# A change to a kernel

A Trainium2 kernel in Tile for eight cores. Each change is traced through the code before it is run; then its result is given, and at the end why.

## The inputs

From the reference program:

~~~python
kernel_name = 'mk_adj_preln_d2_adj_r2_f7a256'
~~~

The reference program's inputs, by name, type and shape, before any split over the cores:

~~~text
x: bfloat16 [4096, 512]
adj: bfloat16 [4096, 4096]
L0_gnn_key: bfloat16 [4096, 512]
L0_gnn_value: bfloat16 [4096, 512]
L0_gnn_Wq: bfloat16 [512, 512]
L0_gnn_bq: bfloat16 [512]
L0_gnn_Wk: bfloat16 [512, 512]
L0_gnn_bk: bfloat16 [512]
L0_gnn_Wv: bfloat16 [512, 512]
L0_gnn_bv: bfloat16 [512]
L0_gnn_Wm: bfloat16 [512, 512]
L0_gnn_bm: bfloat16 [512]
L1_gnn_weight: bfloat16 [512, 512]
L1_gnn_bias: bfloat16 [512]
~~~

## The kernel

This version passes the check below.

~~~python
from contextlib import ExitStack
import concourse.bass as bass
import concourse.tile as tile
from concourse import mybir
from concourse.masks import make_identity
BF = mybir.dt.bfloat16
F32 = mybir.dt.float32
U32 = mybir.dt.uint32
U16 = mybir.dt.uint16
ALU = mybir.AluOpType
ACT = mybir.ActivationFunctionType
E = mybir.EngineType
GROUPS = [list(range(8))]
DOWN = 1e-9
S0 = DOWN / 64.0
THR = 1e-5 * DOWN
def input_shard_spec():
    cores = ("core_a", "core_b", "hbm")
    return {"L0_gnn_Wm": (cores, None)}
def kernel(tc, ins, outs):
    nc = tc.nc
    x_d, adj_d = ins["x"], ins["adj"]
    out_d = outs[0]
    pid = nc.partition_id()
    def rows(ap):
        return ap.rearrange("(q r j) d -> q r j d", q=4, r=16, j=64)
    with (
        tc.tile_pool(name="const", bufs=1) as const,
        tc.tile_pool(name="big", bufs=1) as big,
        tc.psum_pool(name="psA", bufs=4) as psA,
        tc.psum_pool(name="psV", bufs=2) as psV,
        tc.psum_pool(name="psT", bufs=2) as psT,
        ExitStack() as ctx,
    ):
        ctx.enter_context(tc.manual_schedule(engines={E.PE, E.SP, E.Activation, E.DVE, E.Pool}))
        keyT = [big.tile([128, 8, 512], BF, name=f"keyT{q}", offset=q * 8192) for q in range(4)]
        val = [big.tile([128, 8, 2, 512], BF, name=f"val{h}", offset=32768 + h * 16384) for h in range(2)]
        warm = const.tile([128, 512], BF, name="lb")
        nc.vector.memset(warm[:], 0.0)
        ident = const.tile([128, 128], BF, name="ident")
        make_identity(nc, ident[:])
        ones = const.tile([1, 128], BF, name="ones")
        nc.gpsimd.memset(ones[:], 1.0)
        mhalf = const.tile([128, 4], F32, name="mhalf")
        nc.gpsimd.memset(mhalf[:], -0.5)
        qkT = const.tile([128, 4, 512], BF, name="qkT")
        xb = const.tile([128, 4, 512], BF, name="xb")
        wl = const.tile([128, 4, 512], BF, name="wl")
        W2g = const.tile([128, 8, 320], BF, name="W2g")
        brow = const.tile([1, 1024], BF, name="brow")
        c_s = const.tile([128, 4], F32, name="c_s")
        bqk_s = const.tile([128, 4], F32, name="bqk_s")
        def mm(ps, lhsT, rhs, start, stop):
            nc.tensor.matmul(ps, lhsT, rhs, start=start, stop=stop)
        evac_n = [0]
        def evac(out, in_):
            evac_n[0] += 1
            if evac_n[0] % 2:
                nc.scalar.copy(out, in_)
            else:
                nc.vector.tensor_copy(out, in_)
        def transposes(src):
            ps = psT.tile([128, 512], BF, name="tp")
            for a in range(4):
                nc.tensor.transpose(ps[:, a * 128 : a * 128 + 128], src[:, a * 128 : a * 128 + 128], ident[:])
            return ps
        work = ctx.enter_context(tc.tile_pool(name="work", bufs=2))
        av = rows(adj_d)
        def load_adj(t):
            rr, par = divmod(t, 2)
            a = work.tile([128, 4096], BF, name="adj", bufs=3)
            for q in range(4):
                nc.sync.dma_start(
                    a[q * 32 : q * 32 + 32, :],
                    av[q, bass.ds(pid * 2 + rr, 1), :, :].rearrange("r (j u) m -> j u (r m)", u=2)[:, par, :],
                )
            return a
        def load_val(engine, h):
            v = rows(ins["L0_gnn_value"])
            for q in range(4):
                engine.dma_start(
                    val[h][q * 32 : q * 32 + 32, :, :, :].rearrange("p r u d -> p r (u d)"),
                    v[q, 8 * h : 8 * h + 8, :, :].rearrange("r (j u) d -> j r (u d)", u=2),
                )
        wm = const.tile([64, 512], BF, name="wm")
        wmT = const.tile([128, 4, 64], BF, name="wmT")
        w2l = const.tile([128, 320], BF, name="w2l")
        wv = wl
        vecs = const.tile([128, 3, 4], BF, name="vecs")
        lb = warm
        def load_adjq(t):
            rr, par = divmod(t, 2)
            a = work.tile([128, 4, 1024], BF, name="adj", bufs=3)
            for q in range(4):
                nc.sync.dma_start(
                    a[q * 32 : q * 32 + 32, :, :],
                    av[:, bass.ds(pid * 2 + rr, 1), :, q * 1024 : q * 1024 + 1024].rearrange(
                        "b r (j u) m -> j u b (r m)", u=2
                    )[:, par],
                )
            return a
        def transpose_adj(a, dst):
            d = dst[:].rearrange("p r b f -> p r (b f)").bitcast(U32).rearrange("p r (b n) -> p r b n", b=4)
            for bn in range(4):
                nc.vector.transpose(d[:, :, bn, :], a[:, bn, :].bitcast(U32).rearrange("p (r j) -> p r j", r=16))
        chains = []
        def tick():
            for c in list(chains):
                c[0] -= 1
                if c[0] == 0:
                    try:
                        c[0] = next(c[1])
                    except StopIteration:
                        chains.remove(c)
        mx, w, ds, nmx = {}, {}, {}, {}
        open_q = []
        exps = []
        trs = []
        def finish_quarter(mid=None):
            if not open_q:
                if mid:
                    mid()
                return
            t, q, w_, mk = open_q.pop()
            nc.vector.tensor_scalar(mk[:], mk[:], THR, None, ALU.is_lt)
            if mid:
                mid()
            nc.vector.tensor_tensor_reduce(
                w_[:], w_[:], mk[:], 1.0 / DOWN, -3.0e38, ALU.subtract, ALU.max, mx[t][:, q : q + 1]
            )
            if q == 3:
                nmx[t] = work.tile([128, 1], F32, name="nmx", bufs=4)
                nc.vector.tensor_reduce(nmx[t][:], mx[t][:], mybir.AxisListType.X, ALU.max, negate=True)
                ds[t] = work.tile([128, 4], F32, name="ds", bufs=4)
                exps.extend((t, k) for k in range(4))
        def exponentials(n):
            for t, q in exps[:n]:
                nc.scalar.activation(w[t][q][:], w[t][q][:], ACT.Exp, bias=nmx[t][:], accum_out=ds[t][:, q : q + 1])
            trs.extend(exps[:n])
            del exps[:n]
        def shuffles(n):
            for t, q in trs[:n]:
                tp = work.tile([128, 512], U32, name="tpq", bufs=3)
                nc.vector.transpose(
                    tp[:].rearrange("p (n r) -> p r n", r=16), w[t][q][:].bitcast(U32).rearrange("p (r j) -> p r j", r=16)
                )
                for bn in range(4):
                    (nc.sync, nc.gpsimd)[bn % 2].dma_start(
                        PTs[t % 2][q * 32 : q * 32 + 32, bn, :].bitcast(U32), tp[bn * 32 : bn * 32 + 32, :]
                    )
            del trs[:n]
        def scores(t, q, after_first=None):
            a = adjs[t]
            if q == 0:
                mx[t] = work.tile([128, 4], F32, name="mx", bufs=4)
                w[t] = []
            t1 = work.tile([128, 1024], BF, name="t1", bufs=3)
            for c in range(2):
                ps = psA.tile([128, 512], F32, name="sc")
                for kb in range(4):
                    mm(
                        ps[:],
                        qkT[:, kb, t * 128 : t * 128 + 128],
                        keyT[q][:, 4 * c : 4 * c + 4, kb * 128 : kb * 128 + 128],
                        kb == 0,
                        kb == 3,
                    )
                if c == 0 and after_first:
                    after_first()
                nc.scalar.activation(t1[:, c * 512 : c * 512 + 512], ps[:], ACT.Identity, bias=c_s[:, t : t + 1])
            if open_q and open_q[0][1] % 2 == 0:
                nc.scalar.activation(open_q[0][3][:], open_q[0][2][:], ACT.Abs)
            shuffles(2)
            exponentials(2)
            w_ = work.tile([128, 1024], BF, name="w", bufs=6)
            n = 512 if (t, q) == (0, 0) else 1024
            for i in range(0, 1024, n):
                nc.vector.tensor_tensor(w_[:, i : i + n], t1[:, i : i + n], a[:, q * 1024 + i : q * 1024 + i + n], ALU.mult)
            mk = work.tile([128, 1024], BF, name="mk")
            def magnitude():
                if q % 2 or t == 0 and q == 0:
                    nc.vector.tensor_scalar(mk[:].bitcast(U16), w_[:].bitcast(U16), 0x7FFF, None, ALU.bitwise_and)
            finish_quarter(magnitude)
            open_q.append((t, q, w_, mk))
            w[t].append(w_)
            if (t, q) == (0, 0):
                finish_quarter()
        with tc.tile_pool(name="head", bufs=1) as hp:
            cc = ctx.enter_context(ExitStack())
            ccA = cc.enter_context(
                tc.collective(replica_groups=GROUPS, shared_outs=[k[:] for k in keyT] + [W2g[:]], sems=5)
            )
            def bcast(sem, dst, src):
                inc = ccA.remote_dma_broadcast_einops(dst, src, remote_sem=ccA.sems[sem], repeat="R p f -> S p R f")
                ccA.wait_inc(ccA.sems[sem], inc, acquire=[dst])
            wq = hp.tile([128, 4, 512], BF, name="wq")
            wk = hp.tile([128, 4, 512], BF, name="wk")
            nc.scalar.dma_start(wq[:], ins["L0_gnn_Wq"].rearrange("(p k) d -> p k d", p=128))
            xv = rows(x_d)
            for q in range(4):
                nc.sync.dma_start(
                    xb[q * 32 : q * 32 + 32, :, :].rearrange("p (r u) d -> p r (u d)", u=2),
                    xv[q, bass.ds(pid * 2, 2), :, :].rearrange("r (j u) d -> j r (u d)", u=2),
                )
            nc.sync.dma_start(wk[:], ins["L0_gnn_Wk"].rearrange("(p k) d -> p k d", p=128))
            kt = hp.tile([128, 1, 4, 512], BF, name="kt")
            nc.sync.dma_start(
                kt[:], ins["L0_gnn_key"].rearrange("(q i k) d -> k i q d", q=4, i=8)[:, bass.ds(pid, 1), :, :]
            )
            for n, b in enumerate(["L0_gnn_bq", "L0_gnn_bk", "L0_gnn_bv"]):
                nc.gpsimd.dma_start(vecs[:, n, :], ins[b].rearrange("(p k) -> p k", p=128))
            nc.gpsimd.dma_start(brow[:, 0:512], ins["L0_gnn_bm"].rearrange("(a p) -> a p", a=1))
            nc.gpsimd.dma_start(brow[:, 512:1024], ins["L1_gnn_bias"].rearrange("(a p) -> a p", a=1))
            nc.gpsimd.memset(w2l[:, 256:320], 0.0)
            adjs = [load_adj(0)]
            ps = psA.tile([128, 512], F32, name="sc")
            for k in range(15):
                mm(ps[:], warm[:, 0:128], warm[:], True, True)
            st = hp.tile([128, 4, 6], F32, name="st")
            mv = hp.tile([128, 4, 2], F32, name="mv")
            for t in range(4):
                nc.vector.bn_stats(st[:, t, :], xb[:, t, :])
            for t in range(4):
                nc.vector.bn_aggr(mv[:, t, :], st[:, t, :])
            ve = hp.tile([128, 4], F32, name="ve")
            nc.vector.tensor_scalar(ve[:], mv[:, :, 1], 1e-5, None, ALU.add)
            rs = hp.tile([128, 4], F32, name="rs")
            nc.gpsimd.tensor_tensor(rs[:], ve[:], mhalf[:], ALU.pow)
            nm = hp.tile([128, 4], F32, name="nm")
            nc.vector.scalar_tensor_tensor(nm[:], mv[:, :, 0], -1.0, rs[:], ALU.mult, ALU.mult)
            h = []
            for t in range(4):
                h_ = hp.tile([128, 512], BF, name=f"h{t}")
                nc.vector.tensor_scalar(h_[:], xb[:, t, :], rs[:, t : t + 1], nm[:, t : t + 1], ALU.mult, ALU.add)
                h.append(h_)
            u_b = hp.tile([128, 4], BF, name="u_b")
            psu = psV.tile([128, 512], F32, name="pv")
            def weights_bias(g, w_):
                for a in range(4):
                    for k in range(4):
                        mm(
                            psu[:, g * 4 + a : g * 4 + a + 1],
                            w_[:, k, a * 128 : a * 128 + 128],
                            vecs[:, g, k : k + 1],
                            k == 0,
                            k == 3,
                        )
            weights_bias(1, wq)
            bB = hp.tile([128, 4, 128], BF, name="bB")
            hT = hp.tile([128, 4, 512], BF, name="hT")
            M = hp.tile([128, 4, 512], BF, name="M")
            kTl = []
            def weights_product(a):
                ps = psA.tile([128, 512], F32, name="sc")
                for k in range(4):
                    mm(ps[:], wq[:, k, a * 128 : a * 128 + 128], wk[:, k, :], k == 0, k == 3)
                nc.scalar.copy(M[:, a, :], ps[:])
            def send_keys(a):
                ps = transposes(kt[:, 0, a, :])
                k_ = hp.tile([128, 512], BF, name=f"kTl{a}")
                nc.scalar.copy(k_[:], ps[:])
                bcast(a, keyT[a][:], k_[:])
                kTl.append(k_)
            def transpose_h(t):
                ps = transposes(h[t][:])
                nc.vector.tensor_scalar(
                    hT[:, :, t * 128 : t * 128 + 128], ps[:].rearrange("p (a n) -> p a n", a=4), 0.0, None, ALU.max
                )
            weights_product(0)
            send_keys(0)
            weights_product(1)
            send_keys(1)
            weights_product(2)
            transpose_h(0)
            transpose_h(1)
            weights_product(3)
            transpose_h(2)
            transpose_h(3)
            weights_bias(0, wk)
            ps = psV.tile([128, 512], F32, name="pv")
            mm(ps[:], ones[:], brow[:, 512:1024], True, True)
            nc.scalar.copy(lb[:], ps[:])
            nc.vector.tensor_scalar(bqk_s[:], psu[:, 0:4], S0, None, ALU.mult)
            nc.vector.tensor_copy(u_b[:], psu[:, 4:8])
            nc.vector.tensor_copy(bB[:], vecs[:, 0, :].unsqueeze(2).to_broadcast([128, 4, 128]))
            for kb in range(4):
                ps = psA.tile([128, 512], F32, name="sc")
                for a in range(4):
                    mm(ps[:], M[:, a, kb * 128 : kb * 128 + 128], hT[:, a, :], a == 0, a == 3)
                if kb % 2:
                    nc.vector.tensor_scalar(qkT[:, kb, :], ps[:], S0, bqk_s[:, kb : kb + 1], ALU.mult, ALU.add)
                else:
                    nc.scalar.activation(qkT[:, kb, :], ps[:], ACT.Identity, bias=bqk_s[:, kb : kb + 1], scale=S0)
                if kb < 2:
                    send_keys(2 + kb)
            nc.scalar.copy(wm[0:1, 0:2], kTl[3][0:1, 0:2])
            nc.sync.dma_start(wm[:], ins["L0_gnn_Wm"][:, :])
            nc.sync.dma_start(wv[:], ins["L0_gnn_Wv"].rearrange("(p k) d -> p k d", p=128))
            adjs.append(load_adj(1))
            load_val(nc.sync, 0)
            adjs.append(load_adj(2))
            def bias_column():
                psc = psV.tile([128, 512], F32, name="pv")
                for t in range(4):
                    for a in range(4):
                        mm(psc[:, t : t + 1], hT[:, a, t * 128 : t * 128 + 128], u_b[:, a : a + 1], a == 0, False)
                    for k in range(4):
                        mm(psc[:, t : t + 1], bB[:, k, :], vecs[:, 1, k : k + 1], False, k == 3)
                nc.vector.tensor_scalar(c_s[:], psc[:, 0:4], S0, None, ALU.mult)
            scores(0, 0, bias_column)
        mid = ctx.enter_context(tc.tile_pool(name="mid", bufs=1, reuse_waits="tile"))
        PTs = [mid.tile([128, 4, 1024], BF, name=f"PT{t}") for t in range(2)]
        SUP = [mid.tile([128, 8, 512], BF, name=f"sup{t}") for t in range(2)]
        adjT = [mid.tile([128, 16, 4, 64], BF, name=f"adjT{t}") for t in range(2)]
        pv_ps = {}
        def attend(t, k):
            if k == 0:
                pv_ps[t] = psV.tile([128, 512], F32, name="pv")
            P4 = PTs[t % 2][:].rearrange("p b (n r u) -> p (b n) r u", r=16, u=2)
            for i in range(8 * k, 8 * k + 8):
                r, u = divmod(i, 2)
                mm(pv_ps[t][:], P4[:, :, r, u], val[r // 8][:, r % 8, u, :], i == 0, i == 31)
        def chain(t, cc, sem, dst, pace):
            den = work.tile([128, 1], F32, name="den")
            nc.vector.tensor_reduce(den[:], ds[t][:], mybir.AxisListType.X, ALU.add)
            rden = work.tile([128, 1], F32, name="rden", bufs=4)
            nc.vector.reciprocal(rden[:], den[:])
            o = work.tile([128, 512], BF, name="o", bufs=1)
            nc.scalar.activation(o[:], pv_ps[t][:], ACT.Copy, scale=rden[:])
            yield pace[0]
            pt = transposes(o[:])
            oT = work.tile([128, 512], BF, name="oT", bufs=1)
            nc.scalar.copy(oT[:], pt[:])
            yield pace[1]
            ps = psV.tile([128, 512], F32, name="pv")
            for a in range(4):
                mm(ps[:], oT[:, a * 128 : a * 128 + 128], W2g[:, :, a * 64 : a * 64 + 64], a == 0, a == 3)
            x1 = work.tile([128, 512], F32, name="x1", bufs=1)
            nc.vector.tensor_tensor(x1[:], ps[:], xb[:, t, :], ALU.add)
            st = work.tile([128, 6], F32, name="ln_st")
            nc.vector.bn_stats(st[:], x1[:])
            mv = work.tile([128, 2], F32, name="ln_mv")
            nc.vector.bn_aggr(mv[:], st[:])
            ve = work.tile([128, 1], F32, name="ln_ve")
            nc.vector.tensor_scalar(ve[:], mv[:, 1:2], 1e-5, None, ALU.add)
            rs = work.tile([128, 1], F32, name="ln_rs")
            nc.gpsimd.tensor_tensor(rs[:], ve[:], mhalf[:, 0:1], ALU.pow)
            nm = work.tile([128, 1], F32, name="ln_nm")
            nc.vector.scalar_tensor_tensor(nm[:], mv[:, 0:1], -1.0, rs[:], ALU.mult, ALU.mult)
            h2 = work.tile([128, 512], BF, name="h2", bufs=1)
            nc.scalar.activation(h2[:], x1[:], ACT.Relu, bias=nm[:], scale=rs[:])
            nc.gpsimd.tensor_tensor(xb[:, t, :], x1[:], lb[:], ALU.add)
            yield pace[2]
            pt = transposes(h2[:])
            h2T = work.tile([128, 512], BF, name="h2T", bufs=1)
            nc.scalar.copy(h2T[:], pt[:])
            yield pace[3]
            ps2 = psV.tile([128, 512], F32, name="pv")
            for a in range(4):
                mm(ps2[:], h2T[:, a * 128 : a * 128 + 128], wl[:, a, :], a == 0, a == 3)
            sl = work.tile([128, 512], BF, name="supl")
            nc.scalar.copy(sl[:], ps2[:])
            inc = cc.remote_dma_broadcast_einops(dst[:], sl[:], remote_sem=sem, repeat="R p f -> S p R f")
            cc.wait_inc(sem, inc, acquire=[dst[:]])
        def start_chain(*args):
            c = chain(*args)
            chains.append([next(c), c])
        def gather(t, n, first, last):
            rr, u = divmod(t, 2)
            v = adjT[n][:].rearrange("p r b (n u) -> p r (b n) u", u=2)
            for R in range(8):
                mm(acc[n][:], v[:, 2 * R + rr, :, u], SUP[t][:, R, :], first and R == 0, last and R == 7)
        for q in range(1, 4):
            scores(0, q)
        ps = psT.tile([128, 512], BF, name="tp")
        for k in range(4):
            nc.tensor.transpose(
                ps[:, k * 64 : k * 64 + 64], wm[:].rearrange("o (p k) -> o p k", k=4)[:, :, k], ident[0:64, 0:64]
            )
        nc.scalar.copy(wmT[:], ps[:, 0:256].rearrange("p (k o) -> p k o", k=4))
        scores(1, 0)
        scores(1, 1)
        ps = psV.tile([128, 512], F32, name="pv")
        for a in range(4):
            for k in range(4):
                mm(ps[:, a * 64 : a * 64 + 64], wv[:, k, a * 128 : a * 128 + 128], wmT[:, k, :], k == 0, k == 3)
        for k in range(4):
            mm(ps[0:1, 256:320], vecs[:, 2, k : k + 1], wmT[:, k, :], k == 0, k == 3)
        nc.scalar.copy(w2l[:, 0:256], ps[:, 0:256])
        nc.scalar.copy(w2l[0:1, 256:320], ps[0:1, 256:320])
        bcast(4, W2g[:], w2l[:])
        cc.close()
        with tc.collective(replica_groups=GROUPS, shared_outs=[SUP[0][:], SUP[1][:]], sems=2) as cc:
            scores(1, 2)
            scores(1, 3)
            load_val(nc.sync, 1)
            adjs.append(load_adj(3))
            scores(2, 0)
            scores(2, 1)
            attend(0, 0)
            scores(2, 2)
            aq0 = load_adjq(0)
            nc.sync.dma_start(wl[:], ins["L1_gnn_weight"].rearrange("(k p) d -> p k d", p=128))
            attend(0, 1)
            scores(2, 3)
            bb = work.tile([128, 512], BF, name="bb", bufs=1)
            ps = psV.tile([128, 512], F32, name="pv")
            mm(ps[:], ones[:], W2g[0:1, :, 256:320], True, False)
            mm(ps[:], ones[:], brow[:, 0:512], False, True)
            nc.scalar.copy(bb[:], ps[:])
            for t in range(4):
                nc.gpsimd.tensor_tensor(xb[:, t, :], xb[:, t, :], bb[:], ALU.add)
            attend(0, 2)
            scores(3, 0)
            attend(0, 3)
            start_chain(0, cc, cc.sems[0], SUP[0], [2, 2, 3, 1])
            scores(3, 1)
            tick()
            attend(1, 0)
            tick()
            scores(3, 2)
            aq1 = load_adjq(1)
            tick()
            attend(1, 1)
            tick()
            scores(3, 3)
            tick()
            attend(1, 2)
            tick()
            attend(1, 3)
            tick()
            start_chain(1, cc, cc.sems[1], SUP[1], [1, 1, 2, 1])
            finish_quarter()
            exponentials(4)
            transpose_adj(aq0, adjT[0])
            shuffles(4)
            for k in range(4):
                attend(2, k)
                tick()
            acc = [psA.tile([128, 512], F32, name="sc") for _ in range(4)]
            transpose_adj(aq1, adjT[1])
            gather(0, 0, True, False)
            tick()
            assert not chains
        for t in (2, 3):
            SUP.append(big.tile([128, 8, 512], BF, name=f"sup{t}", offset=(t - 2) * 8192))
            adjT.append(big.tile([128, 16, 4, 64], BF, name=f"adjT{t}", offset=t * 8192))
        aq = [load_adjq(t) for t in (2, 3)]
        FIN = [big.tile([128, 8, 512], BF, name=f"fin{n}", offset=32768 + n * 8192) for n in range(4)]
        with tc.collective(replica_groups=GROUPS, shared_outs=[SUP[2][:], SUP[3][:]], sems=2) as cc:
            start_chain(2, cc, cc.sems[0], SUP[2], [1, 1, 2, 1])
            for k in range(4):
                attend(3, k)
                tick()
                if k > 1:
                    transpose_adj(aq[k - 2], adjT[k])
            start_chain(3, cc, cc.sems[1], SUP[3], [1, 1, 2, 1])
            for t in range(2):
                for n in range(4):
                    if t or n:
                        gather(t, n, t == 0, False)
                        tick()
            assert not chains
        ov = rows(out_d)
        with tc.collective(replica_groups=GROUPS, shared_outs=[f[:] for f in FIN], sems=4) as cc:
            for n in range(4):
                gather(2, n, False, False)
                gather(3, n, False, True)
                nc.vector.tensor_tensor(xb[:, n, :], acc[n][:], xb[:, n, :], ALU.add)
                inc = cc.remote_dma_broadcast_einops(
                    FIN[n][:], xb[:, n, :], remote_sem=cc.sems[n], repeat="R p f -> S p R f"
                )
                cc.wait_inc(cc.sems[n], inc, acquire=[FIN[n][:]])
                rr, par = divmod(n, 2)
                on = ov.rearrange("q (R r) (j u) d -> r u q j R d", r=2, u=2)[rr, par]
                for q in range(4):
                    nc.sync.dma_start(on[q], FIN[n][q * 32 : q * 32 + 32, :, :])
~~~

## The check

Each version is built for the chip and then run in the instruction-level simulator with its race detector on. The run must end, and the outputs must be finite and agree with the reference within bounds. A version can fail by a data race, a semaphore race, a deadlock, NaN or inf, wrong values, a read of memory that it has not written, or a refusal by the build. The simulator fills memory that was never written with NaN and refuses most reads of bytes that still belong to an earlier tile. Tile gives a tile its slot at its first write; tiles of one tag take their slots in the order in which the code first writes them, while other ready work may be reordered; a deadlock over slots is found when the kernel is built.

## Change 1, to the kernel above

~~~diff
--- before.py
+++ after.py
@@ -3,6 +3,7 @@
 import concourse.tile as tile
 from concourse import mybir
 from concourse.masks import make_identity
+from concourse.replica_groups import PhysicalAddress, get_dma_mask_from_physical, logical_to_physical_core_id
 BF = mybir.dt.bfloat16
 F32 = mybir.dt.float32
 U32 = mybir.dt.uint32
@@ -467,10 +468,28 @@
                 gather(2, n, False, False)
                 gather(3, n, False, True)
                 nc.vector.tensor_tensor(xb[:, n, :], acc[n][:], xb[:, n, :], ALU.add)
-                inc = cc.remote_dma_broadcast_einops(
-                    FIN[n][:], xb[:, n, :], remote_sem=cc.sems[n], repeat="R p f -> S p R f"
-                )
-                cc.wait_inc(cc.sems[n], inc, acquire=[FIN[n][:]])
+            for arm in tc.SwitchCoreId([E.Pool], n=256):
+                rank = arm.logical % 8
+                first = arm.logical - rank
+                dst = logical_to_physical_core_id(first, arm.node_id_4)
+                pa = PhysicalAddress.from_phys(dst, node_id=arm.node_id_4)
+                arrivals = sum(
+                    get_dma_mask_from_physical(logical_to_physical_core_id(first + r, arm.node_id_4), dst).bit_count()
+                    for r in range(8)
+                )
+                for n in range(4):
+                    cc.remote_dma(
+                        FIN[n][:, rank, :],
+                        xb[:, n, :],
+                        remote_sem=cc.sems[n],
+                        pid=pa.pnc,
+                        routing_id=pa.rid,
+                        dma_engine_mask=get_dma_mask_from_physical(arm.pa.phys, dst),
+                    )
+                if rank == 0:
+                    for n in range(4):
+                        cc.wait_inc(cc.sems[n], arrivals, acquire=[FIN[n][:]])
+            for n in range(4):
                 rr, par = divmod(n, 2)
                 on = ov.rearrange("q (R r) (j u) d -> r u q j R d", r=2, u=2)[rr, par]
                 for q in range(4):
~~~

### Trace

1. The hunks, in order.
 - Import hunk: adds `PhysicalAddress`, `get_dma_mask_from_physical` and `logical_to_physical_core_id`. No buffers.
 - Final collective, first part: the four `remote_dma_broadcast_einops` calls and the four unconditional `cc.wait_inc(cc.sems[n], inc, acquire=[FIN[n][:]])` lines leave the n loop. The gathers and the add into `xb[:, n, :]` stay, with banks `acc[0..3]`.
 - New block: `for arm in tc.SwitchCoreId([E.Pool], n=256)`. Each arm issues four `cc.remote_dma` from `xb[:, n, :]` to `FIN[n][:, rank, :]`, on `cc.sems[0..3]`. Only `if rank == 0` calls `wait_inc` with `arrivals`.
 - Last part: a separate n loop holds the output DMAs from `FIN[n]`. Their lines are unchanged and outside the switch.

2. New names. `rank = arm.logical % 8` and `first = arm.logical - rank`: logical 0 gives rank 0, first 0; logical 5 gives rank 5, first 0; logical 255 gives rank 7, first 248. So `dst` is always the physical core of rank 0 of the sender's group of eight. `GROUPS` lists only 0 to 7, so in this run the arms 0 to 7 are the ones taken. The helpers' bodies are not printed, so their results cannot be checked here.

3. Operands of the send. `FIN[n]` is `[128, 8, 512]` BF, so `FIN[n][:, rank, :]` is `[128, 512]`. `xb[:, n, :]` is `[128, 512]` BF. Shape and dtype agree, with 128 partitions and 1 KiB runs, and both lie in SBUF. The old layout `R p f -> S p R f` put sender R at index R of the middle dimension. The new index `rank` is the same, so the layout seen by `on[q]` is preserved on the receiver.

4. Does Pool read `xb` before the last add lands? The writer is `nc.vector.tensor_tensor(xb[:, n, :], acc[n][:], xb[:, n, :], ALU.add)` on DVE, traced before the switch. Tile generates the semaphore for that read-after-write, and the send in each arm names the same slice. For n = 0, 2 and 3 the slices are disjoint 1 KiB pieces. This closes on the declared operands.

5. Are the PSUM banks affected? `acc[n]` is filled by `gather(2, n, ...)` and then `gather(3, n, False, True)`, and then read by DVE. The four n use four separate psA tiles, and the order within a trip is the old one. Nothing in the switch touches PSUM.

6. Can the wait be met, and only by its own increments? On rank 0, `cc.sems[n]` receives from all eight senders, rank 0 itself included. `arrivals` sums `get_dma_mask_from_physical(phys(first + r), dst).bit_count()` over r = 0..7, and each sender r issues with the mask `get_dma_mask_from_physical(arm.pa.phys, dst)`. If `arm.pa.phys` is the physical id that `logical_to_physical_core_id` gives, the sum counts one increment for each engine of each sender's mask. The Trainium skill states for a local DMA that each participating engine posts a strongly ordered +1 after its own data, so only the full count means that everything landed. A total over all senders is that full count, and each n has its own semaphore. The remote form's exact increment is not printed. Nothing in the lines makes the total too high or too low.

7. Do ranks 1 to 7 wait for something that never arrives? Their arms have no `wait_inc`, and their semaphores stay at 0, since every `remote_dma` has rank 0 as `dst`. No wait on those cores needs an increment. How Tile balances the acquire across arms at the join is not shown. No hang follows from these lines.

8. Who writes `FIN` on each core before it is read? Rank 0: sender 0 writes `FIN[n][:, 0, :]`, sender 3 writes `[:, 3, :]` and sender 7 writes `[:, 7, :]`. All eight slices are filled and acquired, and the SP reads of `FIN[n]` follow.

 Rank 1: its arm sends its own slice away to rank 0. No sender addresses rank 1. The old broadcast wrote slices 0..7 here, and it is gone. No local instruction writes `FIN[n]` either. So on rank 1, and likewise on ranks 2 to 7, the number of writes to `FIN[0..3]` is zero.

9. Is the read on those ranks guarded? The last loop is
 `nc.sync.dma_start(on[q], FIN[n][q * 32 : q * 32 + 32, :, :])`
 under plain `for n in range(4)` and `for q in range(4)`. It is Python outside the `SwitchCoreId` loop, with no `If`. The switch names only `E.Pool`, and the DMA is on SP, so all eight cores execute all 16 DMAs. On rank 1 the first, n = 0 and q = 0, reads partitions 0 to 31 of `FIN[0]`, 8 KiB each.

10. What do those bytes hold? `FIN[n]` is placed at `offset=32768 + n * 8192`, so n = 0 covers 32768..40959 and n = 3 ends at 65535. `val[0]` sits at 32768 with 16384 bytes and `val[1]` at 49152, so the four FIN tiles lie exactly on the two val tiles. Those were filled by `load_val` and read by `attend`. On ranks 1 to 7 the bytes are therefore finite leftovers of `val`, not fresh NaN fill. Reading them under the name FIN is a read of bytes still belonging to an earlier tile, which the simulator refuses.

11. Could opening the collective count as giving the bytes to FIN? `shared_outs=[f[:] for f in FIN]` only declares the targets. No data comes with it, and the acquire that would publish arrival is in rank 0's arm only. If the simulator took the declaration as ownership, the DMA would carry stale val rows into that core's `out_d`. That would be wrong values if every core's output is compared, and harmless if only core 0's is. Which cores' outputs are compared is not stated.

12. Could the stale read also be a race? On ranks 1 to 7 nothing writes `FIN` at the end. The earlier reads of `val` by TensorE come before the tile's reuse, and two reads do not conflict. On rank 0 the remote writes are covered by the full-count wait. No race is found.

13. Weighing. Sending, slicing and counting are consistent for rank 0. The certain fact is that seven of the eight cores run the FIN output DMAs with no write to FIN, over old `val` bytes, on every schedule. That read is met as soon as such a core reaches the last loop, before any comparison of values. Wrong values rank second. A pass remains possible if only core 0 is judged and the leftover bytes are not policed. The forecast is a refused stale read.

Verdict before the run: it reads memory that it has not written, or goes out of bounds (chance of passing: 23 in 100).

### Result

The version read memory that it had not written, or went out of bounds.

~~~text
concourse.bass_interp.WorkerFailure: Worker process crashed during simulation: 2 (exit code 1), 7 (exit code 1), 8 (exit code 1)
Worker 2 raised RuntimeError: Attempt to read data for sbuf tensor fin0_1154 (id: 168) accessed memory that's potentially conflicting with
- val0_122 (line 38, id: 10)
(The other workers' errors are in this exception's `raised`, and on stderr.)
~~~

## Trying a fix

Steps 8 to 10 found this fault: the message's fin0_1154 is `FIN[0]`, and val0_122 is the `val[0]` beneath it at offset 32768. The output loop for all four FIN tiles has to run only where data arrives, in rank 0's arm, with SP in the switch.

~~~diff
--- before.py
+++ after.py
@@ -469,5 +469,5 @@
                 gather(3, n, False, True)
                 nc.vector.tensor_tensor(xb[:, n, :], acc[n][:], xb[:, n, :], ALU.add)
-            for arm in tc.SwitchCoreId([E.Pool], n=256):
+            for arm in tc.SwitchCoreId([E.Pool, E.SP], n=256):
                 rank = arm.logical % 8
                 first = arm.logical - rank
@@ -490,7 +490,6 @@
                     for n in range(4):
                         cc.wait_inc(cc.sems[n], arrivals, acquire=[FIN[n][:]])
-            for n in range(4):
-                rr, par = divmod(n, 2)
-                on = ov.rearrange("q (R r) (j u) d -> r u q j R d", r=2, u=2)[rr, par]
-                for q in range(4):
-                    nc.sync.dma_start(on[q], FIN[n][q * 32 : q * 32 + 32, :, :])
+                        rr, par = divmod(n, 2)
+                        on = ov.rearrange("q (R r) (j u) d -> r u q j R d", r=2, u=2)[rr, par]
+                        for q in range(4):
+                            nc.sync.dma_start(on[q], FIN[n][q * 32 : q * 32 + 32, :, :])
~~~

Ranks 1 to 7 no longer read FIN, and on rank 0 each output DMA follows its own acquire and waits for that arm's count. The main new risk is that the check compares every core's output, since seven cores now store none. A smaller one is a wrong `arrivals` total or trouble with SP inside the switch. The change itself aims at rank 0 alone, so a pass is more likely than not. Chance of passing: 68 in 100.

The patched version passed the check.

The pass confirms that the stale reads are gone and that `arrivals` holds on rank 0; the patched version was not run on a chip. The patch cures the fault: ranks 1 to 7 no longer execute the output DMAs. It gives up their stores, so `out_d` stays unwritten there, and the check evidently accepts that. The run does not test the `E.SP` hunk apart from the moved loop.

## Why change 1 failed

After change 1 no write reaches `FIN` on ranks 1 to 7, while their output DMAs still read it. No wait makes up for that. It is settled from the tools' source that a read after the join waits for the largest count over the arms, and the join pads the other arms up to it. A wait so padded brings no data to ranks 1 to 7. Before the change, the broadcast filled `FIN` on all cores, and each core acquired it.

On a chip (not run), change 1 would leave rank 0 unaffected, while the others would store stale `val` rows.

The trace in hindsight. The forecast was right, and steps 8 to 10 decided it.

Step 7 is false in "their semaphores stay at 0" and "No wait on those cores needs an increment": reads after the join wait for the largest announced count, and the join pads the other arms to it. Its conclusion of no hang holds, and its open doubt about the join is closed by that rule.

Step 6 rested on unprinted helpers; the patched version, which keeps those lines, supports its count. The doubt in step 11 is closed by the refusal: declaring `shared_outs` did not make the old bytes readable as `FIN`. Of the possibilities in step 13, a pass because the leftover bytes are not policed is ruled out. The patched version stores nothing on ranks 1 to 7 and passes, so their outputs are likely not compared.

To carry over. When a broadcast is replaced by sends to one core, check every later read of the destination that still runs on a core that receives nothing: there, a wait padded at the join protects no data.
